# A change to a kernel

A Trainium2 kernel in raw Bass. Each change is traced through the code before it is run; then its result is given, and at the end why.

## The inputs

From the reference program:

~~~python
kernel_name = 'mk_gnn_resnorm_d2_gnn_r64_106df6'
~~~

The reference program's inputs, by name, type and shape:

~~~text
x: float32 [100000, 64]
src: int32 [50000]
dst: int32 [50000]
edge_weight: float32 [50000]
L0_gnn_W_edge: float32 [128, 64]
L0_gnn_b_edge: float32 [64]
L0_gnn_W_res: float32 [64, 64]
L0_gnn_b_res: float32 [64]
L1_gnn_alpha_train: float32 []
~~~

## The kernel

This version passes the check below.

~~~python
import concourse.bass as bass
from concourse import mybir
from contextlib import ExitStack
P = 128
D = 64
N = 100000
E = 50000
G = 4
EB = G * P
NB = 98
ET = NB * G
C = 784
NPAD = P * C
H2 = 2 * G
NT = NPAD + EB
RING = 4
CH = C // NB
LAST = ET + 2 * G
SKIP = 1 << 23
BIG = 3.0e38
FMAX = 3.4028234663852886e38
EPS = 1e-5
def done(b):
    return b + 1
def pair(r, k):
    return 2 * k + r // 2 + 1
def after(eng, sem, value):
    if not (isinstance(value, int) and value <= 0):
        eng.wait_ge(sem, value)
def over(eng, steps, step, peel=1):
    rounds = steps // RING
    for b in range(peel * RING):
        step(b, b % RING, b // RING)
    with eng.Fori(peel, rounds) as k:
        for r in range(RING):
            step(k * RING + r, r, k)
    for b in range(rounds * RING, steps):
        step(b, b % RING, b // RING)
class Chain:
    def __init__(self, eng, sem):
        self.eng, self.sem = eng, sem
    def begin(self, b, size):
        self.base, self.size, self.n = b * size, size, 0
    def mark(self, ins):
        self.n += 1
        ins.then_inc(self.sem, 1)
    def ready(self):
        self.eng.wait_ge(self.sem, self.base + self.n)
    def link(self, ins):
        self.mark(ins)
        self.ready()
    def end(self):
        assert self.n == self.size, self.n
def program(nc, x, src_col, dst_col, next_col, w_col, src_row, dst_row, w_edge, b_edge, w_res, b_res, alpha, out):
    fp32, i32, bf16 = mybir.dt.float32, mybir.dt.int32, mybir.dt.bfloat16
    ALU, ACT, AX = mybir.AluOpType, mybir.ActivationFunctionType, mybir.AxisListType
    ds = bass.ds
    def at(ap):
        return bass.IndirectOffsetOnAxis(ap=ap, axis=0)
    ctx = ExitStack()
    with ctx:
        def sb(name, shape, dt=fp32):
            return ctx.enter_context(nc.sbuf_tensor(name, shape, dt))
        def ps(name):
            return ctx.enter_context(nc.psum_tensor(name, [P, 512], fp32))
        def sem(name):
            return ctx.enter_context(nc.semaphore(name))
        def sem_ring(name, n=RING):
            return [sem(f"{name}{i}") for i in range(n)]
        def table(name, rows, cols):
            return nc.dram_tensor(name, [rows, cols], fp32, kind="Internal").ap()
        xm, ax, ax2, hd = table("xm", NPAD, 2 * D), table("ax", NT, D), table("ax2", NT, D), table("hd", NPAD, D)
        xm_halves = xm.rearrange("n (k d) -> (n k) d", k=2)
        def by_partition(t, c):
            return t.rearrange("(p c) d -> p c d", p=P) if c is None else t[0:c, :].rearrange("(p c) d -> p c d", p=P)
        x_rows, xm_rows, h_rows, out_rows = (by_partition(t, None) for t in (x, xm, hd, out))
        ax2_rows = by_partition(ax2, NPAD)
        ident = sb("ident", [P, P])
        earlier = sb("earlier", [P, G, EB], bf16)
        w1, w2 = sb("w1", [D, D]), sb("w2", [D, D])
        wcat = sb("wcat", [D + 1, 2 * D])
        zero = sb("zero", [P, CH * D])
        alph = sb("alph", [P, 4])
        eps = sb("eps", [P, 1])
        srci, dsti, nexti = sb("srci", [P, LAST], i32), sb("dsti", [P, LAST], i32), sb("nexti", [P, LAST], i32)
        srcf, wcol, seen = sb("srcf", [P, LAST]), sb("wcol", [P, LAST]), sb("seen", [P, LAST])
        addi, maxi = sb("addi", [P, LAST], i32), sb("maxi", [P, LAST], i32)
        idx, sidx = sb("idx", [P, RING, G], i32), sb("sidx", [P, RING, G], i32)
        rows = sb("rows", [P, RING, H2, 2 * D])
        srow = sb("srow", [P, RING, EB], i32)
        xT = sb("xT", [D + 1, 2, 2 * EB])
        sums = sb("sums", [P, 2, G, D])
        same = sb("same", [P, RING, G, EB], bf16)
        dwin = sb("dwin", [D, RING, EB + 1], i32)
        pen = sb("pen", [D, 2, EB])
        run = sb("run", [D, 2, EB])
        junk = sb("junk", [P, EB])
        xbuf = same[:, :, :, :].rearrange("p r g e -> p (r g e)").bitcast(fp32).rearrange("p (r c d) -> p r c d", r=RING, c=CH)
        parts = sb("parts", [P, 2, G, 3, D], bf16)
        store = sb("store", [P, ET * D])
        used = [0]
        def carve(parts, *shape):
            size = 1
            for s in shape:
                size *= s
            lo = used[0]
            used[0] += size
            assert used[0] <= ET * D
            names = "abcd"[:len(shape)]
            spec = f"p ({' '.join(names)}) -> p {' '.join(names)}"
            return store[0:parts, lo:lo + size].rearrange(spec, **dict(zip(names, shape)))
        made = carve(P, RING, H2, D)
        tmp = carve(P, 3, H2 * D)
        cent, sq = carve(P, 2, H2 * D), carve(P, 2, H2 * D)
        total, factor = carve(P, 2, H2), carve(P, 2, 3, H2)
        rest = carve(P, 3, G * D)
        fh, fa, fo, fw = (carve(P, RING, CH * D) for _ in range(4))
        fv = carve(P, 2, CH * D)
        fstat, fmv, fscale = carve(P, 2, CH, 6), carve(P, RING, CH, 2), carve(P, RING, 3, CH)
        def wide(name):
            return ctx.enter_context(nc.psum_tensor(name, [P, 1024], fp32))
        pT, pM = wide("pT"), wide("pM")
        pS = [wide("pS0"), wide("pS1")]
        pB = [pM[:, 0:EB], pM[:, EB:2 * EB]]
        loaded, prep, consts_made, sums_made, zero_made = (sem(n) for n in ("loaded", "prep", "consts_made", "sums_made", "zero_made"))
        tables_zeroed, wcat_made, alpha_exp, alpha_made = (sem(n) for n in ("tables_zeroed", "wcat_made", "alpha_exp", "alpha_made"))
        set_up, holds = sem("set_up"), sem("holds")
        p1_gath, p1_dwin, m_srow = sem_ring("p1_gath"), sem_ring("p1_dwin"), sem_ring("m_srow")
        xm_in, xm_out = sem_ring("xm_in"), sem_ring("xm_out")
        p1_xT, p1_xTs, p1_b, p1_run, p1_back, p1_store, p1_idx, p1_chain = (
            sem(n) for n in ("p1_xT", "p1_xTs", "p1_b", "p1_run", "p1_back", "p1_store", "p1_idx", "p1_chain"))
        index_chain, m_ring, m_idx, m_tick, m_seen, m_chain = (sem(n) for n in ("index_chain", "m_ring", "m_idx", "m_tick", "m_seen", "m_chain"))
        m_sc = sem_ring("m_sc", 2)
        phase = {}
        for ph in "ab":
            s = {n: sem_ring(f"{ph}_{n}") for n in ("gath", "srow", "din", "dout")}
            s.update({n: sem(f"{ph}_{n}") for n in (
                "xT", "xTs", "mm", "used", "cent", "sq", "var", "sd", "same", "vals", "sum", "sums", "idx", "sidx", "sc", "landed", "dh", "chain")})
            phase[ph] = s
        f_in, f_out = sem_ring("f_in"), sem_ring("f_out")
        f_diff, f_used, f_stats, f_var, f_sd, f_recip, f_scale, f_done, f_clip, sums_in = (
            sem(n) for n in ("f_diff", "f_used", "f_stats", "f_var", "f_sd", "f_recip", "f_scale", "f_done", "f_clip", "sums_in"))
        block = ctx.enter_context(nc.Block())
        @block.sync
        def _(sp):
            for dram, tile in ((src_col, srci[:, :]), (dst_col, dsti[:, :]), (next_col, nexti[:, :]), (w_col, wcol[:, :]),
                               (w_edge[0:D, :], w1[:, :]), (w_edge[D:2 * D, :], w2[:, :]), (w_res, wcat[0:D, D:2 * D]),
                               (b_edge, wcat[D:D + 1, 0:D]), (b_res, wcat[D:D + 1, D:2 * D]),
                               (alpha.to_broadcast([P, 1]), alph[:, 0:1])):
                sp.dma_start(tile, dram).then_inc(loaded, 16)
            def windows(b, r, k):
                after(sp, p1_run, done(b - RING))
                sp.dma_start(dwin[:, r, :], dst_row[:, ds(b * EB, EB + 1)].to_broadcast([D, EB + 1])).then_inc(p1_dwin[r], 16)
                after(sp, xm_out[r], 16 * k)
                sp.dma_start(xbuf[:, r, :, 0:D], x_rows[:, ds(b * CH, CH), :]).then_inc(xm_in[r], 16)
            over(sp, NB, windows)
            for n, ph in enumerate("ab"):
                s = phase[ph]
                if ph == "a":
                    def src_window(b, r, k):
                        after(sp, m_seen, done(b - RING))
                        sp.dma_start(srow[:, r, :], src_row[:, ds(b * EB, EB)].to_broadcast([P, EB])).then_inc(m_srow[r], 16)
                    over(sp, NB, src_window)
                    for q in range(2):
                        sp.wait_ge(m_sc[q], 64 * NB // 2)
                    sp.wait_ge(m_seen, NB)
                def store_h(b, r, k):
                    sp.wait_ge(s["dh"], done(b))
                    sp.dma_start(h_rows[:, ds((b + n * NB) * G, G), :], made[:, r, G:H2, :]).then_inc(s["dout"][r], 16)
                def feed(b, r, k):
                    after(sp, s["same"], done(b - RING))
                    sp.dma_start(srow[:, r, :], src_row[:, ds(b * EB, EB)].to_broadcast([P, EB])).then_inc(s["srow"][r], 16)
                    after(sp, s["used"], done(b - RING))
                    sp.dma_start(rows[:, r, G:H2, :], xm_rows[:, ds((b + n * NB) * G, G), :]).then_inc(s["din"][r], 16)
                    if not (isinstance(b, int) and b < RING):
                        store_h(b - RING, r, k)
                over(sp, NB, feed)
                for b in range(NB - RING, NB):
                    store_h(b, b % RING, b // RING)
                for r in range(RING):
                    sp.wait_ge(s["dout"][r], 16 * ((NB - r + RING - 1) // RING))
            sp.wait_ge(sums_in, 1)
            def store_out(b, r, k):
                sp.wait_ge(f_done, done(b))
                sp.dma_start(out_rows[:, ds(b * CH, CH), :], fo[:, r, :].rearrange("p (c d) -> p c d", c=CH)).then_inc(f_out[r], 16)
            def load(b, r, k):
                after(sp, f_used, done(b - RING))
                sp.dma_start(fh[:, r, :].rearrange("p (c d) -> p c d", c=CH), h_rows[:, ds(b * CH, CH), :]).then_inc(f_in[r], 16)
                sp.dma_start(fa[:, r, :].rearrange("p (c d) -> p c d", c=CH), ax2_rows[:, ds(b * CH, CH), :]).then_inc(f_in[r], 16)
                if not (isinstance(b, int) and b < RING):
                    store_out(b - RING, r, k)
            over(sp, NB, load)
            for b in range(NB - RING, NB):
                store_out(b, b % RING, b // RING)
            for r in range(RING):
                sp.wait_ge(f_out[r], 16 * ((NB - r + RING - 1) // RING))
        @block.gpsimd
        def _(pool):
            def hold(sem, value):
                pool.wait_ge(sem, value)
                pool.sem_inc(holds, 1)
            nc.gpsimd.memset(ident[:, :], 0.0).then_inc(prep, 1)
            nc.gpsimd.memset(earlier[:, :, :], 1.0).then_inc(prep, 1)
            pool.wait_ge(prep, 2)
            nc.gpsimd.affine_select(out=ident[:, :], in_=ident[:, :], compare_op=ALU.not_equal, fill=1.0, base=0,
                                    pattern=[[-1, P]], channel_multiplier=1).then_inc(consts_made, 1)
            nc.gpsimd.affine_select(out=earlier[:, :, :], in_=earlier[:, :, :], compare_op=ALU.is_gt, fill=0.0, base=0,
                                    pattern=[[P, G], [-1, EB]], channel_multiplier=1).then_inc(consts_made, 1)
            nc.gpsimd.iota(addi[:, :].rearrange("p (b g) -> p b g", g=G), pattern=[[0, NB + 2], [P, G]], base=NPAD,
                           channel_multiplier=1).then_inc(consts_made, 1)
            def gather_x(b, r, k):
                hold(p1_idx, done(b))
                for g in range(G):
                    nc.gpsimd.indirect_dma_start(rows[:, r, g, 0:D], None, x, at(idx[:, r, g:g + 1])).then_inc(p1_gath[r], 16)
            over(pool, NB, gather_x)
            for r in range(RING):
                pool.wait_ge(xm_out[r], 16 * ((NB - r + RING - 1) // RING))
            def put_max(b, r, k):
                hold(m_ring, done(b))
                hold(m_idx, done(b))
                for g in range(G):
                    nc.gpsimd.indirect_dma_start(xm_halves, at(sidx[:, r, g:g + 1]), sums[:, r % 2, g, :], None,
                                                 bounds_check=2 * NPAD - 1, oob_is_err=False).then_inc(m_sc[r % 2], 16)
                if not (isinstance(b, int) and b == 0):
                    hold(m_sc[1 - r % 2], 64 * pair(r - 1, k))
                    pool.sem_inc(m_tick, 1)
            over(pool, NB, put_max)
            for q in range(2):
                pool.wait_ge(m_sc[q], 64 * NB // 2)
            pool.sem_inc(m_tick, 1)
            pool.wait_ge(tables_zeroed, 16 * 2 * (NB + 1))
            for ph, source, width, target in (("a", xm, 2 * D, ax), ("b", ax, D, ax2)):
                s = phase[ph]
                def gather(r, b):
                    hold(s["idx"], done(b))
                    for g in range(G):
                        nc.gpsimd.indirect_dma_start(rows[:, r, g, 0:width], None, source,
                                                     at(idx[:, r, g:g + 1])).then_inc(s["gath"][r], 16)
                for b in range(RING - 1):
                    gather(b, b)
                def turn(b, r, k):
                    if not (isinstance(b, int) and b + RING - 1 >= NB):
                        gather((r + RING - 1) % RING, b + RING - 1)
                    if not (isinstance(b, int) and b == 0):
                        pool.wait_ge(s["sc"], 64 * b)
                        pool.sem_inc(s["landed"], 1)
                    hold(s["sums"], done(b))
                    hold(s["sidx"], done(b))
                    for g in range(G):
                        nc.gpsimd.indirect_dma_start(target, at(sidx[:, r, g:g + 1]), sums[:, r % 2, g, :], None,
                                                     compute_op=ALU.add).then_inc(s["sc"], 16)
                over(pool, NB, turn)
                pool.wait_ge(s["sc"], 64 * NB)
                pool.sem_inc(s["landed"], 1)
            pool.sem_inc(sums_in, 1)
            def difference(b, r, k):
                pool.wait_ge(f_in[r], 32 * (k + 1))
                after(pool, f_used, done(b - 2))
                nc.gpsimd.tensor_tensor(fv[:, r % 2, :], fa[:, r, :], fh[:, r, :], ALU.subtract).then_inc(f_diff, 1)
            over(pool, NB, difference)
        @block.scalar
        def _(act):
            act.wait_ge(loaded, 160)
            nc.scalar.activation(alph[:, 1:2], alph[:, 0:1], ACT.Exp, scale=-1.0).then_inc(alpha_exp, 1)
            act.wait_ge(zero_made, 1)
            act.wait_ge(set_up, 1)
            def back(b, r, k):
                act.wait_ge(p1_back, done(b))
                nc.scalar.activation(store[:, ds(b * (G * D), G * D)], pS[r % 2][:, 0:G * D], ACT.Copy).then_inc(p1_store, 1)
            def evac(b, r, k):
                q = r % 2
                act.wait_ge(xm_in[r], 16 * (k + 1))
                act.dma_start(xm_rows[:, ds(b * CH, CH), :], xbuf[:, r, :, :]).then_inc(xm_out[r], 16)
                act.wait_ge(p1_xT, done(b))
                after(act, p1_b, done(b - 2))
                nc.scalar.activation(xT[0:D, q, 0:EB], pT[0:D, 0:EB], ACT.Copy).then_inc(p1_xTs, 1)
                if not (isinstance(b, int) and b == 0):
                    back(b - 1, (r - 1) % RING, k)
            over(act, NB, evac)
            back(NB - 1, (NB - 1) % RING, 0)
            act.wait_ge(p1_store, NB)
            def stage(b, r, k):
                after(act, m_tick, done(b - 2))
                nc.scalar.activation(sums[:, r % 2, :, :].rearrange("p g d -> p (g d)"), store[:, ds(b * (G * D), G * D)],
                                     ACT.Copy).then_inc(m_ring, 1)
                for t in (ax, ax2):
                    act.dma_start(t[0:NPAD, :].rearrange("(p c) d -> p c d", p=P)[:, ds(b * CH, CH), :],
                                  zero[:, :].rearrange("p (c d) -> p c d", c=CH)).then_inc(tables_zeroed, 16)
            over(act, NB, stage)
            for t in (ax, ax2):
                act.dma_start(t[NPAD:NT, :].rearrange("(p c) d -> p c d", p=P),
                              zero[:, 0:G * D].rearrange("p (c d) -> p c d", c=G)).then_inc(tables_zeroed, 16)
            for ph, lo in (("a", 0), ("b", G)):
                s = phase[ph]
                def sums_out(b, r, k):
                    act.wait_ge(s["sum"], done(b))
                    after(act, s["landed"], done(b - 2))
                    nc.scalar.activation(sums[:, r % 2, :, :], pS[r % 2][:, :].rearrange("p (g c) -> p g c", g=G)[:, :, 0:D],
                                         ACT.Copy).then_inc(s["sums"], 1)
                def evac_xT(b, r, k):
                    act.wait_ge(s["xT"], done(b))
                    after(act, s["mm"], done(b - 2))
                    nc.scalar.activation(xT[0:D, r % 2, lo * P:2 * EB], pT[0:D, lo * P:2 * EB], ACT.Copy).then_inc(s["xTs"], 1)
                def step(b, r, k):
                    if not (isinstance(b, int) and b + 1 >= NB):
                        evac_xT(b + 1, (r + 1) % RING, k)
                    if not (isinstance(b, int) and b == 0):
                        sums_out(b - 1, (r - 1) % RING, k)
                    q = r % 2
                    act.wait_ge(s["cent"], done(b))
                    nc.scalar.activation(sq[:, q, lo * D:H2 * D], cent[:, q, lo * D:H2 * D], ACT.Square).then_inc(s["sq"], 1)
                    act.wait_ge(s["var"], done(b))
                    nc.scalar.activation(factor[:, q, 0, lo:H2], total[:, 1, lo:H2], ACT.Sqrt, scale=1.0 / D,
                                         bias=eps[:, 0:1]).then_inc(s["sd"], 1)
                if ph == "a":
                    act.wait_ge(m_tick, NB)
                evac_xT(0, 0, 0)
                over(act, NB, step)
                sums_out(NB - 1, (NB - 1) % RING, 0)
            def result(b, r, k):
                act.wait_ge(f_scale, done(b))
                after(act, f_out[r], 16 * k)
                for c in range(CH):
                    ins = nc.scalar.activation(fo[:, r, c * D:(c + 1) * D], fw[:, r, c * D:(c + 1) * D], ACT.Identity,
                                               scale=fscale[:, r, 1, c:c + 1], bias=fscale[:, r, 2, c:c + 1])
                ins.then_inc(f_done, 1)
            def last(b, r, k):
                act.wait_ge(f_var, done(b))
                nc.scalar.activation(fscale[:, r, 0, :], fmv[:, r, :, 1], ACT.Sqrt, bias=eps[:, 0:1]).then_inc(f_sd, 1)
                if not (isinstance(b, int) and b == 0):
                    result(b - 1, (r - 1) % RING, k if r else k - 1)
            over(act, NB, last, peel=2)
            result(NB - 1, (NB - 1) % RING, (NB - 1) // RING)
        @block.vector
        def _(dve):
            v = nc.vector
            nc.vector.memset(zero[:, :], 0.0).then_inc(zero_made, 1)
            v.memset(eps[:, :], EPS)
            v.memset(xT[D:D + 1, :, :], 1.0)
            v.memset(xbuf[:, :, :, D:2 * D], -BIG).then_inc(set_up, 1)
            dve.wait_ge(loaded, 160)
            v.tensor_tensor(wcat[0:D, 0:D], w1[:, :], w2[:, :], ALU.subtract).then_inc(wcat_made, 1)
            dve.wait_ge(consts_made, 3)
            v.tensor_tensor(wcat[0:D, D:2 * D], wcat[0:D, D:2 * D], ident[0:D, 0:D], ALU.add).then_inc(wcat_made, 1)
            dve.wait_ge(alpha_exp, 1)
            ch = Chain(dve, alpha_made)
            ch.begin(0, 3)
            ch.link(v.tensor_scalar_add(alph[:, 2:3], alph[:, 1:2], 1.0))
            ch.link(v.reciprocal(alph[:, 3:4], alph[:, 2:3]))
            ch.link(v.tensor_scalar(alph[:, 2:3], alph[:, 3:4], 1e-7, 1.0 - 1e-7, ALU.max, ALU.min))
            ch.end()
            dve.wait_ge(consts_made, 3)
            ch = Chain(dve, index_chain)
            ch.begin(0, 5)
            ch.link(v.tensor_copy(srcf[:, :], srci[:, :]))
            ch.link(v.tensor_tensor(seen[:, :], nexti[:, :], dsti[:, :], ALU.not_equal))
            ch.link(v.tensor_scalar(maxi[:, :], dsti[:, :], 2.0, float(1 - SKIP), ALU.mult, ALU.add))
            ch.link(v.tensor_tensor(maxi[:, :], maxi[:, :], seen[:, :], ALU.mult))
            ch.link(v.tensor_scalar(maxi[:, :], maxi[:, :], 1.0, float(SKIP), ALU.mult, ALU.add))
            ch.end()
            def columns(ring, source, b, r, sem):
                if isinstance(b, int) and b >= NB:
                    return
                v.tensor_copy(ring[:, r, :], source[:, ds(b * G, G)]).then_inc(sem, 1)
            for b in range(RING):
                columns(idx, srci, b, b, p1_idx)
            ch = Chain(dve, p1_chain)
            def scan(b, r, k):
                q = r % 2
                ch.begin(b, 2)
                dve.wait_ge(p1_dwin[r], 16 * (k + 1))
                ch.link(v.tensor_tensor(pen[:, q, :], dwin[:, r, 0:EB], dwin[:, r, 1:EB + 1], ALU.subtract))
                ch.link(v.tensor_scalar(pen[:, q, :], pen[:, q, :], -1.0, BIG, ALU.max, ALU.mult))
                dve.wait_ge(p1_b, done(b))
                columns(idx, srci, b + RING, r, p1_idx)
                after(dve, p1_back, done(b - 2))
                first = isinstance(b, int) and b == 0
                v.tensor_tensor_scan(run[:, q, :], pen[:, q, :], pB[q][0:D, :],
                                     -BIG if first else run[:, 1 - q, EB - 1:EB], ALU.add, ALU.max).then_inc(p1_run, 1)
                dve.wait_ge(p1_run, done(b))
                ch.end()
            over(dve, NB, scan)
            ch = Chain(dve, m_chain)
            def count(b, r, k):
                ch.begin(b, G)
                after(dve, m_tick, done(b - RING))
                columns(sidx, maxi, b, r, m_idx)
                dve.wait_ge(m_srow[r], 16 * (k + 1))
                for g in range(G):
                    w = (g + 1) * P
                    ch.link(v.scalar_tensor_tensor(out=junk[:, 0:w], in0=srow[:, r, 0:w], scalar=srcf[:, ds(b * G + g, 1)],
                                                   in1=earlier[:, g, 0:w], op0=ALU.is_equal, op1=ALU.mult,
                                                   accum_out=seen[:, ds(b * G + g, 1)]))
                v.sem_inc(m_seen, 1)
                ch.end()
            over(dve, NB, count)
            ch = Chain(dve, index_chain)
            ch.base, ch.size, ch.n = 5, 4, 0
            v.memset(seen[:, ET:LAST], 0.0)
            ch.link(v.tensor_scalar(seen[:, 0:ET], seen[:, 0:ET], 1.0, None, ALU.min))
            ch.link(v.tensor_tensor(srcf[:, :], addi[:, :], srcf[:, :], ALU.subtract))
            ch.link(v.tensor_tensor(srcf[:, :], srcf[:, :], seen[:, :], ALU.mult))
            ch.link(v.tensor_tensor(addi[:, :], srcf[:, :], srci[:, :], ALU.add))
            ch.end()
            v.tensor_copy(srcf[:, :], srci[:, :]).then_inc(sums_made, 1)
            dve.wait_ge(sums_made, 1)
            for q in range(2):
                dve.wait_ge(m_sc[q], 64 * NB // 2)
            v.memset(xT[D:D + 1, :, EB:2 * EB], 1.0).then_inc(set_up, 1)
            for n, (ph, lo) in enumerate((("a", 0), ("b", G))):
                s = phase[ph]
                ch = Chain(dve, s["chain"])
                def compare(b, r, k, g):
                    w = (g + 1) * P
                    if g == 0:
                        dve.wait_ge(s["srow"][r], 16 * (k + 1))
                        after(dve, s["sum"], done(b - RING))
                    ins = v.tensor_scalar(same[:, r, g, 0:w], srow[:, r, 0:w], srcf[:, ds(b * G + g, 1)], None, ALU.is_equal)
                    if g == G - 1:
                        ins.then_inc(s["same"], 1)
                def step(b, r, k):
                    q = r % 2
                    n_groups = H2 - lo
                    ch.begin(b, 10)
                    def of_groups(ap):
                        return ap.rearrange("p (g o) -> p g o", o=1).to_broadcast([P, ap.shape[1], D])
                    def next_compare(g):
                        if not (isinstance(b, int) and b + 1 >= NB):
                            compare(b + 1, (r + 1) % RING, k + (r + 1) // RING, g)
                    t = [tmp[:, j, lo * D:H2 * D] for j in range(3)]
                    t3 = [u.rearrange("p (g d) -> p g d", d=D) for u in t]
                    c, c3 = cent[:, q, lo * D:H2 * D], cent[:, q, lo * D:H2 * D].rearrange("p (g d) -> p g d", d=D)
                    product = pM[:, :].rearrange("p (g d) -> p g d", d=2 * D)[:, lo:H2, :]
                    value = made[:, r, 0:G, :]
                    after(dve, s["dout"][r], 16 * k)
                    if ph == "b":
                        dve.wait_ge(s["gath"][r], 64 * (k + 1))
                        ch.mark(v.tensor_tensor(value, rows[:, r, 0:G, 0:D], of_groups(wcol[:, ds(b * G, G)]), ALU.mult))
                    def split(stage):
                        if stage == 0:
                            after(dve, s["sum"], done(b - 2))
                        hi, mid, low = (parts[:, q, :, i, :] for i in range(3))
                        flat = [rest[:, i, :].rearrange("p (g d) -> p g d", g=G) for i in range(2)]
                        ch.ready()
                        if stage == 0:
                            ch.mark(v.tensor_copy(hi, value))
                        elif stage == 1:
                            ch.mark(v.tensor_tensor(flat[0], value, hi, ALU.subtract))
                        elif stage == 2:
                            ch.mark(v.tensor_copy(mid, flat[0]))
                        else:
                            v.tensor_tensor(low, flat[0], mid, ALU.subtract).then_inc(s["vals"], 1)
                    dve.wait_ge(s["mm"], done(b))
                    if ph == "b":
                        split(0)
                    ins = v.tensor_tensor(t3[0], product[:, :, 0:D], rows[:, r, lo:H2, D:2 * D], ALU.add)
                    if ph == "b":
                        split(1)
                    ch.mark(ins)
                    after(dve, s["landed"], done(b - RING))
                    columns(sidx, addi, b, r, s["sidx"])
                    ch.ready()
                    ch.mark(v.scalar_tensor_tensor(out=t[1], in0=t[0], scalar=FMAX, in1=t[0], op0=ALU.is_le, op1=ALU.mult))
                    if ph == "b":
                        split(2)
                    else:
                        next_compare(0)
                        ch.ready()
                    ins = v.scalar_tensor_tensor(out=t3[2], in0=t3[1], scalar=0.0, in1=product[:, :, D:2 * D], op0=ALU.max, op1=ALU.add)
                    ch.mark(ins)
                    if ph == "b":
                        split(3)
                        next_compare(0)
                    next_compare(1)
                    ch.ready()
                    v.sem_inc(s["used"], 1)
                    columns(idx, dsti, b + RING, r, s["idx"])
                    ch.link(v.tensor_reduce(total[:, 0, lo:H2], t3[2], AX.X, ALU.add))
                    v.scalar_tensor_tensor(out=c3, in0=of_groups(total[:, 0, lo:H2]), scalar=-1.0 / D, in1=t3[2],
                                           op0=ALU.mult, op1=ALU.add).then_inc(s["cent"], 1)
                    next_compare(2)
                    dve.wait_ge(s["sq"], done(b))
                    v.tensor_reduce(total[:, 1, lo:H2], sq[:, q, lo * D:H2 * D].rearrange("p (g d) -> p g d", d=D), AX.X,
                                    ALU.add).then_inc(s["var"], 1)
                    next_compare(3)
                    dve.wait_ge(s["sd"], done(b))
                    ch.link(v.reciprocal(factor[:, q, 1, lo:H2], factor[:, q, 0, lo:H2]))
                    if ph == "a":
                        ch.link(v.tensor_tensor(factor[:, q, 1, 0:G], factor[:, q, 1, 0:G], wcol[:, ds(b * G, G)], ALU.mult))
                    ch.mark(v.tensor_tensor(made[:, r, lo:H2, :], c3, of_groups(factor[:, q, 1, lo:H2]), ALU.mult))
                    if ph == "a":
                        for stage in range(4):
                            split(stage)
                    else:
                        ch.ready()
                    v.sem_inc(s["dh"], 1)
                    ch.end()
                if ph == "b":
                    dve.wait_ge(phase["a"]["landed"], NB)
                    v.tensor_scalar(wcol[:, :], wcol[:, :], alph[:, 2:3], None, ALU.mult).then_inc(alpha_made, 1)
                    dve.wait_ge(alpha_made, 4)
                for b in range(RING):
                    columns(idx, dsti, b, b, s["idx"])
                for g in range(G):
                    compare(0, 0, 0, g)
                over(dve, NB, step)
            ch = Chain(dve, f_clip)
            def statistics(b, r):
                for c in range(CH):
                    ins = v.bn_stats(fstat[:, r % 2, c, :], fw[:, r, c * D:(c + 1) * D])
                ins.then_inc(f_stats, 1)
            def moments(b, r):
                dve.wait_ge(f_stats, done(b))
                v.sem_inc(holds, 1)
                for c in range(CH):
                    ins = v.bn_aggr(fmv[:, r, c, :], fstat[:, r % 2, c, :])
                ins.then_inc(f_var, 1)
            def scale(b, r):
                dve.wait_ge(f_sd, done(b))
                v.reciprocal(fscale[:, r, 1, :], fscale[:, r, 0, :]).then_inc(f_recip, 1)
                dve.wait_ge(f_recip, done(b))
                v.scalar_tensor_tensor(out=fscale[:, r, 2, :], in0=fmv[:, r, :, 0], scalar=-1.0, in1=fscale[:, r, 1, :],
                                       op0=ALU.mult, op1=ALU.mult).then_inc(f_scale, 1)
            def last(b, r, k):
                peeled = b if isinstance(b, int) else NB
                ch.begin(b, 2)
                dve.wait_ge(f_diff, done(b))
                d, t = fv[:, r % 2, :], tmp
                ch.mark(v.tensor_scalar(t[:, 0, :], d, 0.0, 10.0, ALU.max, ALU.min))
                if peeled >= 1:
                    dve.wait_ge(f_used, done(b - 1))
                    statistics(b - 1, (r - 1) % RING)
                ch.ready()
                ch.mark(v.scalar_tensor_tensor(out=t[:, 1, :], in0=d, scalar=0.0, in1=t[:, 0, :], op0=ALU.min, op1=ALU.add))
                if peeled >= 1:
                    moments(b - 1, (r - 1) % RING)
                ch.ready()
                after(dve, f_done, done(b - RING))
                v.scalar_tensor_tensor(out=fw[:, r, :], in0=t[:, 1, :], scalar=-10.0, in1=fh[:, r, :],
                                       op0=ALU.max, op1=ALU.add).then_inc(f_used, 1)
                if peeled >= 2:
                    scale(b - 2, (r - 2) % RING)
                ch.end()
            over(dve, NB, last)
            dve.wait_ge(f_used, NB)
            statistics(NB - 1, (NB - 1) % RING)
            moments(NB - 1, (NB - 1) % RING)
            scale(NB - 2, (NB - 2) % RING)
            scale(NB - 1, (NB - 1) % RING)
        @block.tensor
        def _(pe):
            pe.wait_ge(consts_made, 3)
            pe.wait_ge(loaded, 160)
            pe.wait_ge(set_up, 1)
            pe.wait_ge(wcat_made, 2)
            def hold(sem, value):
                if not (isinstance(value, int) and value <= 0):
                    pe.wait_ge(sem, value)
                    pe.sem_inc(holds, 1)
            def turn_back(b, r, k):
                q = r % 2
                hold(p1_run, done(b))
                hold(p1_store, done(b - 2))
                for g in range(G):
                    ins = nc.tensor.transpose(pS[q][:, g * D:(g + 1) * D], run[:, q, g * P:(g + 1) * P], ident[0:D, 0:D])
                ins.then_inc(p1_back, 1)
            def first(b, r, k):
                q = r % 2
                hold(p1_gath[r], 64 * (k + 1))
                hold(p1_xTs, done(b - 1))
                for g in range(G):
                    ins = nc.tensor.transpose(pT[0:D, g * P:(g + 1) * P], rows[:, r, g, 0:D], ident[:, :])
                ins.then_inc(p1_xT, 1)
                hold(p1_xTs, done(b))
                hold(p1_run, done(b - 2))
                nc.tensor.matmul(pB[q][0:D, :], w2[:, :], xT[0:D, q, 0:EB], start=True, stop=True).then_inc(p1_b, 1)
                if not (isinstance(b, int) and b == 0):
                    turn_back(b - 1, (r - 1) % RING, k)
            over(pe, NB, first)
            turn_back(NB - 1, (NB - 1) % RING, 0)
            pe.wait_ge(set_up, 2)
            for ph, lo in (("a", 0), ("b", G)):
                s = phase[ph]
                def add_up(b, r, k):
                    q = r % 2
                    hold(s["vals"], done(b))
                    hold(s["same"], done(b))
                    hold(s["sums"], done(b - 2))
                    for i in range(G):
                        for j in range(i, G):
                            for part in range(3):
                                ins = nc.tensor.matmul(pS[q][:, i * 4 * D:i * 4 * D + D], same[:, r, j, i * P:(i + 1) * P],
                                                       parts[:, q, j, part, :], start=(j == i and part == 0),
                                                       stop=(j == G - 1 and part == 2))
                    ins.then_inc(s["sum"], 1)
                def turn(b, r, k):
                    if ph == "a":
                        hold(s["gath"][r], 64 * (k + 1))
                    hold(s["din"][r], 16 * (k + 1))
                    hold(s["xTs"], done(b - 1))
                    for g in range(lo, H2):
                        ins = nc.tensor.transpose(pT[0:D, g * P:(g + 1) * P], rows[:, r, g, 0:D], ident[:, :])
                    ins.then_inc(s["xT"], 1)
                def step(b, r, k):
                    q = r % 2
                    hold(s["xTs"], done(b))
                    hold(s["used"], done(b - 1))
                    for g in range(lo, H2):
                        ins = nc.tensor.matmul(pM[:, g * 2 * D:(g + 1) * 2 * D], xT[:, q, g * P:(g + 1) * P], wcat[:, :],
                                               start=True, stop=True)
                    ins.then_inc(s["mm"], 1)
                    if not (isinstance(b, int) and b + 1 >= NB):
                        turn(b + 1, (r + 1) % RING, k + (r + 1) // RING)
                    if not (isinstance(b, int) and b == 0):
                        add_up(b - 1, (r - 1) % RING, k)
                turn(0, 0, 0)
                over(pe, NB, step)
                add_up(NB - 1, (NB - 1) % RING, 0)
def kernel(x, src, dst, edge_weight, L0_gnn_W_edge, L0_gnn_b_edge, L0_gnn_W_res, L0_gnn_b_res, L1_gnn_alpha_train):
    import numpy as np
    import concourse.bacc as bacc
    from concourse.bass_utils import run_bass_kernel_spmd
    def padded(a, length, fill):
        full = np.full((length,), fill, a.dtype)
        full[:a.shape[0]] = a
        return full
    def columns(a):
        return np.ascontiguousarray(a.reshape(LAST, P).T)
    x, src, dst, w = (np.asarray(a) for a in (x, src, dst, edge_weight))
    long = LAST * P
    x_full = np.zeros((NPAD, D), x.dtype)
    x_full[:N] = x
    src_p, dst_p, w_p = padded(src, long, 0), padded(dst, long + 1, N), padded(w, long, 0)
    next_p = dst_p[1:].copy()
    next_p[ET * P - 1:] = N + 1
    before = np.full((1, ET * P + 1), -1, dst.dtype)
    before[0, 1:] = dst_p[:ET * P]
    arrays = {
        "x": x_full, "src_col": columns(src_p), "dst_col": columns(dst_p[:long]), "next_col": columns(next_p), "w_col": columns(w_p),
        "src_row": src_p[:ET * P].reshape(1, -1), "dst_row": before,
        "w_edge": np.asarray(L0_gnn_W_edge), "b_edge": np.asarray(L0_gnn_b_edge).reshape(1, D),
        "w_res": np.asarray(L0_gnn_W_res), "b_res": np.asarray(L0_gnn_b_res).reshape(1, D),
        "alpha": np.asarray(L1_gnn_alpha_train).reshape(1, 1),
    }
    arrays = {f"in_{n}": np.ascontiguousarray(a) for n, a in arrays.items()}
    nc = bacc.Bacc("TRN2", target_bir_lowering=False, num_devices=1)
    args = [nc.dram_tensor(n, a.shape, mybir.dt.from_np(a.dtype), kind="ExternalInput").ap() for n, a in arrays.items()]
    out = nc.dram_tensor("out", (NPAD, D), mybir.dt.float32, kind="ExternalOutput").ap()
    program(nc, *args, out)
    got = run_bass_kernel_spmd(nc, [arrays], core_ids=[0]).results[0]["out"]
    return got[:N]
~~~

## The check

Each version is built for the chip and then run in the instruction-level simulator with its race detector on. The run must end, and the outputs must be finite and agree with the reference within bounds. A version can fail by a data race, a semaphore race, a deadlock, NaN or inf, wrong values, a read of memory that it has not written, or a refusal by the build. The simulator fills memory that was never written with NaN and refuses most reads of bytes that still belong to an earlier tile.

## Change 1, to the kernel above

~~~diff
--- before.py
+++ after.py
@@ -114,13 +114,14 @@
         cent, sq = carve(P, 2, H2 * D), carve(P, 2, H2 * D)
         total, factor = carve(P, 2, H2), carve(P, 2, 3, H2)
         rest = carve(P, 3, G * D)
-        fh, fa, fo, fw = (carve(P, RING, CH * D) for _ in range(4))
-        fv = carve(P, 2, CH * D)
+        fh, fa, fo = (carve(P, RING, CH * D) for _ in range(3))
+        fv, fpos, fneg = (carve(P, 2, CH * D) for _ in range(3))
         fstat, fmv, fscale = carve(P, 2, CH, 6), carve(P, RING, CH, 2), carve(P, RING, 3, CH)
         def wide(name):
             return ctx.enter_context(nc.psum_tensor(name, [P, 1024], fp32))
         pT, pM = wide("pT"), wide("pM")
         pS = [wide("pS0"), wide("pS1")]
+        pR = [t[:, 0:CH * D] for t in (pT, pM, *pS)]
         pB = [pM[:, 0:EB], pM[:, EB:2 * EB]]
         loaded, prep, consts_made, sums_made, zero_made = (sem(n) for n in ("loaded", "prep", "consts_made", "sums_made", "zero_made"))
         tables_zeroed, wcat_made, alpha_exp, alpha_made = (sem(n) for n in ("tables_zeroed", "wcat_made", "alpha_exp", "alpha_made"))
@@ -138,8 +139,8 @@
                 "xT", "xTs", "mm", "used", "cent", "sq", "var", "sd", "same", "vals", "sum", "sums", "idx", "sidx", "sc", "landed", "dh", "chain")})
             phase[ph] = s
         f_in, f_out = sem_ring("f_in"), sem_ring("f_out")
-        f_diff, f_used, f_stats, f_var, f_sd, f_recip, f_scale, f_done, f_clip, sums_in = (
-            sem(n) for n in ("f_diff", "f_used", "f_stats", "f_var", "f_sd", "f_recip", "f_scale", "f_done", "f_clip", "sums_in"))
+        f_diff, f_sum, f_stats, f_var, f_sd, f_recip, f_scale, f_done, f_clip, sums_in = (
+            sem(n) for n in ("f_diff", "f_sum", "f_stats", "f_var", "f_sd", "f_recip", "f_scale", "f_done", "f_clip", "sums_in"))
         block = ctx.enter_context(nc.Block())
         @block.sync
         def _(sp):
@@ -184,7 +185,7 @@
                 sp.wait_ge(f_done, done(b))
                 sp.dma_start(out_rows[:, ds(b * CH, CH), :], fo[:, r, :].rearrange("p (c d) -> p c d", c=CH)).then_inc(f_out[r], 16)
             def load(b, r, k):
-                after(sp, f_used, done(b - RING))
+                after(sp, f_sum, done(b - RING))
                 sp.dma_start(fh[:, r, :].rearrange("p (c d) -> p c d", c=CH), h_rows[:, ds(b * CH, CH), :]).then_inc(f_in[r], 16)
                 sp.dma_start(fa[:, r, :].rearrange("p (c d) -> p c d", c=CH), ax2_rows[:, ds(b * CH, CH), :]).then_inc(f_in[r], 16)
                 if not (isinstance(b, int) and b < RING):
@@ -255,7 +256,7 @@
             pool.sem_inc(sums_in, 1)
             def difference(b, r, k):
                 pool.wait_ge(f_in[r], 32 * (k + 1))
-                after(pool, f_used, done(b - 2))
+                after(pool, f_clip, done(b - 2))
                 nc.gpsimd.tensor_tensor(fv[:, r % 2, :], fa[:, r, :], fh[:, r, :], ALU.subtract).then_inc(f_diff, 1)
             over(pool, NB, difference)
         @block.scalar
@@ -321,7 +322,7 @@
                 act.wait_ge(f_scale, done(b))
                 after(act, f_out[r], 16 * k)
                 for c in range(CH):
-                    ins = nc.scalar.activation(fo[:, r, c * D:(c + 1) * D], fw[:, r, c * D:(c + 1) * D], ACT.Identity,
+                    ins = nc.scalar.activation(fo[:, r, c * D:(c + 1) * D], pR[r][:, c * D:(c + 1) * D], ACT.Identity,
                                                scale=fscale[:, r, 1, c:c + 1], bias=fscale[:, r, 2, c:c + 1])
                 ins.then_inc(f_done, 1)
             def last(b, r, k):
@@ -404,8 +405,6 @@
             ch.end()
             v.tensor_copy(srcf[:, :], srci[:, :]).then_inc(sums_made, 1)
             dve.wait_ge(sums_made, 1)
-            for q in range(2):
-                dve.wait_ge(m_sc[q], 64 * NB // 2)
             v.memset(xT[D:D + 1, :, EB:2 * EB], 1.0).then_inc(set_up, 1)
             for n, (ph, lo) in enumerate((("a", 0), ("b", G))):
                 s = phase[ph]
@@ -496,18 +495,23 @@
                     v.sem_inc(s["dh"], 1)
                     ch.end()
                 if ph == "b":
-                    dve.wait_ge(phase["a"]["landed"], NB)
                     v.tensor_scalar(wcol[:, :], wcol[:, :], alph[:, 2:3], None, ALU.mult).then_inc(alpha_made, 1)
                     dve.wait_ge(alpha_made, 4)
                 for b in range(RING):
                     columns(idx, dsti, b, b, s["idx"])
                 for g in range(G):
                     compare(0, 0, 0, g)
+                if ph == "a":
+                    for q in range(2):
+                        dve.wait_ge(m_sc[q], 64 * NB // 2)
+                else:
+                    dve.wait_ge(phase["a"]["landed"], NB)
                 over(dve, NB, step)
-            ch = Chain(dve, f_clip)
             def statistics(b, r):
+                dve.wait_ge(f_sum, done(b))
+                v.sem_inc(holds, 1)
                 for c in range(CH):
-                    ins = v.bn_stats(fstat[:, r % 2, c, :], fw[:, r, c * D:(c + 1) * D])
+                    ins = v.bn_stats(fstat[:, r % 2, c, :], pR[r][:, c * D:(c + 1) * D])
                 ins.then_inc(f_stats, 1)
             def moments(b, r):
                 dve.wait_ge(f_stats, done(b))
@@ -515,38 +519,35 @@
                 for c in range(CH):
                     ins = v.bn_aggr(fmv[:, r, c, :], fstat[:, r % 2, c, :])
                 ins.then_inc(f_var, 1)
-            def scale(b, r):
+            def inverse(b, r):
                 dve.wait_ge(f_sd, done(b))
                 v.reciprocal(fscale[:, r, 1, :], fscale[:, r, 0, :]).then_inc(f_recip, 1)
+            def shift(b, r):
                 dve.wait_ge(f_recip, done(b))
                 v.scalar_tensor_tensor(out=fscale[:, r, 2, :], in0=fmv[:, r, :, 0], scalar=-1.0, in1=fscale[:, r, 1, :],
                                        op0=ALU.mult, op1=ALU.mult).then_inc(f_scale, 1)
             def last(b, r, k):
                 peeled = b if isinstance(b, int) else NB
-                ch.begin(b, 2)
+                q = r % 2
                 dve.wait_ge(f_diff, done(b))
-                d, t = fv[:, r % 2, :], tmp
-                ch.mark(v.tensor_scalar(t[:, 0, :], d, 0.0, 10.0, ALU.max, ALU.min))
+                after(dve, f_sum, done(b - 2))
+                v.tensor_scalar(fpos[:, q, :], fv[:, q, :], 0.0, 10.0, ALU.max, ALU.min)
+                v.tensor_scalar(fneg[:, q, :], fv[:, q, :], 0.0, -10.0, ALU.min, ALU.max).then_inc(f_clip, 1)
                 if peeled >= 1:
-                    dve.wait_ge(f_used, done(b - 1))
                     statistics(b - 1, (r - 1) % RING)
-                ch.ready()
-                ch.mark(v.scalar_tensor_tensor(out=t[:, 1, :], in0=d, scalar=0.0, in1=t[:, 0, :], op0=ALU.min, op1=ALU.add))
+                if peeled >= 2:
+                    inverse(b - 2, (r - 2) % RING)
                 if peeled >= 1:
                     moments(b - 1, (r - 1) % RING)
-                ch.ready()
-                after(dve, f_done, done(b - RING))
-                v.scalar_tensor_tensor(out=fw[:, r, :], in0=t[:, 1, :], scalar=-10.0, in1=fh[:, r, :],
-                                       op0=ALU.max, op1=ALU.add).then_inc(f_used, 1)
                 if peeled >= 2:
-                    scale(b - 2, (r - 2) % RING)
-                ch.end()
+                    shift(b - 2, (r - 2) % RING)
             over(dve, NB, last)
-            dve.wait_ge(f_used, NB)
             statistics(NB - 1, (NB - 1) % RING)
+            inverse(NB - 2, (NB - 2) % RING)
             moments(NB - 1, (NB - 1) % RING)
-            scale(NB - 2, (NB - 2) % RING)
-            scale(NB - 1, (NB - 1) % RING)
+            shift(NB - 2, (NB - 2) % RING)
+            inverse(NB - 1, (NB - 1) % RING)
+            shift(NB - 1, (NB - 1) % RING)
         @block.tensor
         def _(pe):
             pe.wait_ge(consts_made, 3)
@@ -616,6 +617,16 @@
                 turn(0, 0, 0)
                 over(pe, NB, step)
                 add_up(NB - 1, (NB - 1) % RING, 0)
+            for ph in "ab":
+                pe.wait_ge(phase[ph]["sums"], NB)
+            def add_parts(b, r, k):
+                hold(f_in[r], 32 * (k + 1))
+                hold(f_clip, done(b))
+                hold(f_done, done(b - RING))
+                for n, part in enumerate((fpos[:, r % 2, :], fneg[:, r % 2, :], fh[:, r, :])):
+                    ins = nc.tensor.matmul(pR[r], ident[:, :], part, start=(n == 0), stop=(n == 2))
+                ins.then_inc(f_sum, 1)
+            over(pe, NB, add_parts)
 def kernel(x, src, dst, edge_weight, L0_gnn_W_edge, L0_gnn_b_edge, L0_gnn_W_res, L0_gnn_b_res, L1_gnn_alpha_train):
     import numpy as np
     import concourse.bacc as bacc
~~~

### Trace

1. The hunks in order.
 - Carves: `fw` (RING slots of 512) goes; `fpos`, `fneg` (2 slots each) come.
 - `pR`: 512-column views of `pT`, `pM`, `pS[0]`, `pS[1]`.
 - Semaphore `f_used` becomes `f_sum`; sp `load` waits on `f_sum`.
 - Pool `difference` waits on `f_clip` at `done(b - 2)`.
 - ACT `result` reads `pR[r]`.
 - DVE: the `m_sc` waits and the `landed` wait move below the prologue `columns` and `compare` calls.
 - DVE final phase: clips to `fpos`/`fneg`, `statistics` on PSUM, `scale` split into `inverse` and `shift`.
 - PE: waits for `sums`, then `add_parts`, three matmuls per block.

2. Space. CH = 784/98 = 8, so CH*D = 512. Before: 4·4·512 + 2·512 = 9216 words. After: 3·4·512 + 3·2·512 = 9216 words. The total is unchanged, so the `carve` assertion holds as before.

3. PSUM shape. `wide` tensors are [128, 1024] fp32, 4 KiB, two banks; four of them fill 8 banks. `pR[r]` is 512 fp32, exactly the first bank of each. One matmul output of 512 columns fits one bank. Operands: `ident` [128,128] fp32 stationary, moving [128,512] fp32 in SBUF: legal. The pB pieces are the two halves of `pM`, old phase only.

4. Arithmetic. Old: max(min(d,0) + clip(d,0,10), -10) + h = clip(d,-10,10)+h. New: clip(d,0,10) + min/max(d,0,-10) + h, the same sum. fp32 through the identity: products by 1 and 0; finite inputs give no NaN. The kernel already trusts fp32 transposes and fp32 matmuls.

5. PE final phase. Which engines still use the four banks? `pT`: last PE transposes were evacuated by ACT (`xTs`), which precedes `sums_out(NB-1)` on ACT. ACT is strict FIFO, and `s["sums"]` increments on completion; PE waits `sums` >= 98 for both phases. Is an earlier ACT read of pT thereby ordered? PE itself waited `hold(s["xTs"], done(b))` for b = 97, so directly. `pM`: DVE readers `product`; phase b block 97's read completes before `s["used"]` = 98. PE's last wait on `used` is `done(b-1)` = 97 at b = 97. Does anything later cover it? `add_up(97)` holds `vals` >= 98. In phase b, `vals` comes from `split(3)`, placed after the second product read, `t3[2]`, in DVE order.

6. Question: does `vals` = 98 cover completion of the `t3[2]` read? That instruction is marked, then `split(3)` runs: its `ch.ready()` waits for chain count including that mark, because `ch.mark(ins)` comes before `split(3)`. So `low` starts only after the `t3[2]` instruction completed, and `vals` increments after. PE waits `vals` 98, hence pM is free of readers. `pS`: ACT reads end with `sums` 98. Closed.

7. `add_parts`, r and waits. Block 0: `f_in[0]` >= 32, `f_clip` >= 1, f_done skipped. Writes `pR[0]`, `f_sum` 1. Block 4: `f_done` >= 1 so ACT finished `pR[0]`. Did DVE's `bn_stats` on `pR[0]` finish? f_done(0) follows f_scale(0), which follows f_recip, f_sd, f_var, f_stats on that block; every link is a wait. Closed. A bank has one writer and, during stats, reader DVE; ACT `result` reads after f_scale, so no two engines meet in one bank. Other banks differ by r.

8. `f_clip` counting. Formerly a Chain, 2 per block; now 1 per block, on `fneg`. The `fpos` instruction just before has no increment. PE waits `f_clip` for both parts. Does completion of `fneg` imply completion of `fpos`? The kernel leans on same-engine in-order completion elsewhere: `v.memset(eps)`, `v.memset(xT...)` then one `set_up` increment read across engines, and `ins.then_inc` on the last of a loop. The Trainium skill states the ScalarE/VectorE queues are strict FIFO. Pool's overwrite of `fv` on `f_clip` rests on the same. Closed.

9. `fpos`/`fneg` reuse: DVE block 2 waits `f_sum` >= 1, so PE finished reading slot 0. `fv` reuse: pool block 2 waits `f_clip` >= 1. sp `load` block 4 waits `f_sum` >= 1: fh slot 0 was read by PE block 0, and by pool. `fa` slot 0 is read by pool only; f_sum 1 follows f_clip 1, follows f_diff 1. Closed.

10. Is `fh` seen by PE? It waits `f_in[r]` itself at 32(k+1), both DMAs. Could a third load's increments mix? Reload needs f_sum of the previous block, so 32 per trip only.

11. DVE loop order. Block 0: clip only. Block 1: clip, `statistics(0)` waits f_sum 1, `moments(0)` → f_var 1. Block 2: waits f_diff 3, f_sum 1, clip, statistics(1) waits f_sum 2, `inverse(0)` waits f_sd 1, moments(1), `shift(0)`. PE f_sum 2 needs f_clip 2, given. ACT: `last(0)` f_sd 1; `last(1)` needs f_var 2 first, then result(0) needs f_scale 1: both come in DVE block 2. Is f_var 2 before or independent of f_scale 1? moments(1) precedes shift(0), neither waits ACT beyond f_sd 1. No cycle. PE block 4 needs f_done 1: ACT result(0) after block 2's shift. DVE block 5 statistics(4) fine. The result for f_done(b-4) always comes earlier. Tail: statistics(97), inverse(96) needing f_sd 97, moments(97), shift(96), inverse(97), shift(97). Closed.

12. Buffer `fstat[r%2]`: statistics(2) rewrites slot 0 after moments(0) on DVE itself; the race detector's view: inverse(0) waited f_sd 1, which follows f_var 1, but that lies after statistics(2)? statistics(2) is in block 3; inverse(0) is in block 2. Closed. `fmv[r]`, `fscale[r]` slots: moments(4) in block 5 rewrites fmv slot 0, read by shift(0) in block 2 (DVE) and ACT's f_sd read; inverse(4) rewrites fscale[0] row 1 in block 6, read by ACT result(0), whose f_done 1 is a PE wait before f_sum 5, waited by statistics(4). ACT writes row 0 itself. Closed.

13. Carve reuse. `fpos`, `fneg`, `fv` live in `store`, last touched in pass 1 and m-phase by ACT's `stage`, or never by phases a and b, being separate carves. ACT stage reads precede phase a, and `m_ring` holds chain through pool to `sums_in` and sp loads; `fpos` is written by DVE after f_diff. Ordered.

14. Moved `m_sc` wait. The prologue now runs before it: `memset xT[64, :, EB:]`, `columns(idx, ...)`, `compare(0)` into `same`. `idx` was read by pool's pass 1 gathers; DVE block 97 of scan waited p1_b 98, covering their completion. `xbuf` aliases `same`: its slots are read by ACT's `xm_out` DMAs. Slot 0's stores must complete before `same[:,0]` is written. Which DVE wait covers `xm_out`? Pool waits all `xm_out` before `put_max`; DVE `count` waits `m_tick` at `done(b-4)`; m_tick follows put_max on pool, after those waits. So b = 97 waits m_tick 94. Covered.

15. compare(0) waits `s["srow"][0]` >= 16. sp issues feed only after its own `m_sc` waits and m_seen 98. No DVE wait for m_sc is needed for progress: count's m_seen is done. `srcf` was rewritten before, `sums_made` waited. For `sidx` in step: m_sc wait precedes `over`. `made` overlaps `store`: step waits m_sc, which follows staging of all blocks. `set_up` 2 now reaches PE early: PE turn(0) needs gath and din, `pT` free since pass 1 and pM pB reads by scan: PE's mm needs xTs(0); ACT's evac waits m_tick NB. `p1_run` 98 waited. Closed.

16. Moved `landed` wait, phase b. The prologue writes `wcol`, `idx`, `same[0]`. `wcol` readers are DVE only. `idx` slots: phase a's last gathers, blocks 94-97, read idx; DVE waited `mm` 98 of phase a, PE waited gath for block 97 and earlier. Covered. `compare(0)` in phase b has `after` skipped (b<RING), writing `same[:,0]`, last read by phase a's `add_up(96)` (96%4=0). Which wait covers sum 97? Formerly `landed` 98 did. Now: compare waits `srow[0]` >= 16 of phase b; sp's phase b `feed(0)` is issued after phase a's `dout` waits, which follow `dh` only, on DVE. In phase a, `split(0)` at b=97 waits `sum` done(95) = 96. Nothing waits sum 97 on that path; dh(97) does not follow PE's add_up(96).

17. Is add_up(96) otherwise forced before? PE step(97): matmul mm(97), then add_up(96). DVE mm 98 says only the matmuls before it. add_up(96) is 30 matmuls after it on PE, while DVE runs block 97's remaining chain, sp stores h and waits, then loads srow with a DMA near 2 µs. Time usually separates them, but no semaphore does. The `s["srow"]` feed in phase b waits none on phase a's `sum`. The other prologue compares at g = 1..3 write the same slot. Step(0) of phase b comes after the `landed` wait, so `same[:,1]` (block 97's) is covered for compare(1).

18. Does `xTs` or ACT reach DVE otherwise? sq/sd at b=97: ACT `step(97)` performs `sums_out(96)` before `Square(97)`: `act.wait_ge(s["sum"], done(96))` = 97, then sq 98. DVE waits `sq` >= 98 at b=97. So sum 97 is reached before DVE finishes step 97. This corrects steps 16 and 17: slot 0's readers are ordered.

19. Weighing. The riskiest moved access, `compare(0)` of phase b into `same[:,0]`, is closed by `dve.wait_ge(s["sq"], done(b))` behind ACT's `sums_out(96)`. PSUM reuse is closed by `vals`, `xTs` and `sums`. `bn_stats` and the activation read fp32 PSUM as their only tensor input, which is legal. The forecast is a pass, with small residual doubt over the detector's treatment of unmarked neighbours.

Verdict before the run: it passes the check (chance of passing: 83 in 100).

### Result

The version failed with a data race.

~~~text
RaceCondition: Single-core race (core 0)
WRITE(idx) without proper synchronization with prior op READ(idx) that updates a_gath2 to 1552, but this WRITE only waited on a_gath2 >= 1536.
Prior Instruction I-1321 :  PL DMACopy out=[dt.float32@rows_set+2048:[[4096, 128], [1, 128]]] in=[dt.float32@xm_set:[[128, 100352], [1, 128]], dt.int32@idx_set+8:[[16, 128], [1, 1]], R[Pool_last_index_1319]] queue=qPoolDynamic mode=Copy oob_is_err=True cce_op=AluOpType.bypass single_packet=False ant_dge_precooked=False  update:S[a_gath2]+=16
Current Instruction I-3630 : DVE TensorCopy out=[dt.int32@idx_set+8:[[16, 128], [1, 4]]] in=[dt.int32@dsti_set+8:[[400, 128], [1, 4]]]  update:S[b_idx]++1
~~~

## Trying a fix

The DVE write is the phase b prologue `columns(idx, dsti, 2, 2, s["idx"])`. Slot 2's real blocks, 2 to 94, account for 24 · 64 = 1536 counts of `a_gath2`. The read reaching 1552 belongs to a surplus block. In the loop `b` is no int, so `turn` at b = 95 also gathers block 98 into slot 2, which step 16 overlooked. PE never waits for that block. The old `landed` wait covered its reads: later scatters on the pool queue finish after it. The change moved that wait below the `columns` calls. The `idx` writes can follow `landed` again. The phase b `compare` writes need only `sum` 97, carried by `sq` 98, so they may stay early. Putting `columns` after both waits is the narrow cure; restoring the waits above everything would undo more.

~~~diff
--- before.py
+++ after.py
@@ -498,6 +498,4 @@
                     v.tensor_scalar(wcol[:, :], wcol[:, :], alph[:, 2:3], None, ALU.mult).then_inc(alpha_made, 1)
                     dve.wait_ge(alpha_made, 4)
-                for b in range(RING):
-                    columns(idx, dsti, b, b, s["idx"])
                 for g in range(G):
                     compare(0, 0, 0, g)
@@ -507,4 +505,6 @@
                 else:
                     dve.wait_ge(phase["a"]["landed"], NB)
+                for b in range(RING):
+                    columns(idx, dsti, b, b, s["idx"])
                 over(dve, NB, step)
             def statistics(b, r):
~~~

All four phase b `idx` writes now follow `landed` 98, the order that passed before the change. `compare(0)` waits only for `srow`, which sp issues without needing any `idx` count of the new phase, so the order adds no cycle; the counts stay equal. The remaining risk is a fault the first hid: the early write to `same[:, 0]` in phase b, or the new PSUM tail, which this run had not been shown to reach. Chance of passing: 82 in 100.

The patched version passed the check.

The run confirms that ordering the phase b `idx` writes behind `landed` 98 clears the race, and that the PSUM tail and the early `compare` pass; it was not run on a chip. The patch cures the fault. It gives up the early `columns` calls, in phase a as well, where they had raised nothing ahead of the `m_sc` waits. The gather past the last block stays in `turn` in both phases; its guard is another place to mend.

## Why change 1 failed

The deciding rule is the detector's: a write to `idx` must be ordered after the gather that reads it. DVE's symbolic b = 94 had written that gather's indices through `columns(idx, dsti, b + RING, r, s["idx"])`. Before the change `landed` stood above the prologue write, behind the scatters of blocks 95 to 97, issued after the gather on the same queue. On one queue of one DMA engine, a later DMA's increment lands only after every earlier write, the gather's own increment among them; that is how the scatters' wait covered the gather's read of `idx`. The queue alone does not make whole DMAs finish in order.

On a chip this looks harmless (not run): either index value is a valid row of `xm`, the gathered rows are never used, and phase b's gather of that slot follows the pool's scatter wait.

The trace in hindsight. Step 16 went wrong: "phase a's last gathers, blocks 94-97, read idx; DVE waited `mm` 98 of phase a, PE waited gath for block 97 and earlier. Covered." It took the last gather to be block 97. Running the last symbolic trip, b = 95 and r = 3, gives `gather(2, 98)`. `LAST = ET + 2 * G`, which provides index columns for blocks 98 and 99, was a printed hint that such overruns exist.

Step 10 also misstates a wait: the reload of a slot needs `f_sum` of the block four earlier, not of the previous block. The suspicion about `same[:,0]` in steps 16 and 17 was rightly withdrawn in step 18 through `sq`. The patched version keeps that early `compare` and passed, so no second fault showed.

To carry over. When a wait between two phases is moved below buffer writes, run the last symbolic `Fori` trip of every prefetch: an `isinstance(b, int)` guard does not stop it, and an extra prefetch past NB may have had only that wait to order it.
